# A change to a kernel

A Trainium2 kernel in raw Bass for eight cores. Each change is traced through the code before it is run; then its result is given, and at the end why.

## The inputs

From the reference program:

~~~python
kernel_name = 'mk_seq_postln_d1_jaxref_1024_29d540'
~~~

The reference program's inputs, by name, type and shape, before any split over the cores:

~~~text
L0_attn_x: float32 [1, 16384, 1024]
L0_attn_qkv_w: float32 [1024, 3072]
L0_attn_qkv_b: float32 [3072]
L0_attn_rq_w: float32 [1024, 256]
L0_attn_rq_b: float32 [256]
L0_attn_rkv_w: float32 [1024, 512]
L0_attn_rkv_b: float32 [512]
L0_attn_rout_w: float32 [256, 1024]
L0_attn_rout_b: float32 [1024]
L0_attn_out_w: float32 [1024, 1024]
L0_attn_out_b: float32 [1024]
L0_attn_gl_w: float32 [64, 1]
L0_attn_gr_w: float32 [64, 1]
L0_ffn_router_w: float32 [16, 1024]
L0_ffn_correction_bias: float32 [16]
L0_ffn_gate_w: float32 [16, 1024, 256]
L0_ffn_up_w: float32 [16, 1024, 256]
L0_ffn_down_w: float32 [16, 256, 1024]
L0_ffn_shared_gate_w: float32 [2048, 1024]
L0_ffn_shared_up_w: float32 [2048, 1024]
L0_ffn_shared_down_w: float32 [1024, 2048]
~~~

## The kernel

This version passes the check below. Parts that the changes do not touch are left out, as marked.

~~~python
import numpy as np
import concourse.bass as bass
import concourse.mybir as mybir
from concourse.alu_op_type import AluOpType as OP
from concourse.bass_utils import run_bass_kernel_spmd
from contextlib import ExitStack
F32 = mybir.dt.float32
BF16 = mybir.dt.bfloat16
I32 = mybir.dt.int32
U32 = mybir.dt.uint32
AF = mybir.ActivationFunctionType
AXX = mybir.AxisListType.X
NEGF = -1e9
NT = 79
def R3(a):
    return a.rearrange("(n p) m -> p n m", p=128)
INPUTS = [("x_all", [16384, 1024]), ("x_own", [2048, 1024]),
          ("x_halo", [128, 1024]), ("qkv_w", [1024, 3072]),
          ("rq_w", [1024, 256]), ("rkv_w", [1024, 512]),
          ("rout_w", [256, 1024]), ("out_w", [1024, 1024]),
          ("router_wT", [1024, 16]), ("wx_in", [128, 16, 6144]),
          ("gu_in", [128, 16, 2048]), ("sdw_in", [128, 16384]), ("ident_in", [128, 128]),
# ... lines 23 to 30 left out
SCRATCH = [("local_sp", [128, 8, 2048], BF16), ("y1_sp", [16, 128, 1024], F32),
           ("hs_sp", [16, 128, 16, 128], BF16),
           ("xs_sp", [NT * 128, 1024], BF16), ("ys_sp", [NT * 128, 1024], F32)]
CONSTS_SP = [("routbt", [128, 8]), ("latflag", [128, 16])]
CONSTS_GE = [("rep16", [16, 8, 128]), ("glgr", [128, 16, 16]), ("latmask", [128, 16, 64])]
# ... lines 36 to 40 left out
def declare(nc, ctx):
# ... lines 42 to 44 left out
    for nm, shp in INPUTS:
        k.d[nm] = nc.dram_tensor(nm, shp, F32, kind="ExternalInput").ap()
    for nm, shp, dt in SCRATCH:
        k.d[nm] = nc.dram_tensor(nm, shp, dt, kind="Internal").ap()
    k.d["out"] = nc.dram_tensor("out", [2048, 1024], F32, kind="ExternalOutput").ap()
    k.t = {}
    for nm, shp, dt in [("ident", [128, 128], BF16), ("corr", [128, 16], F32), ("epsv", [128, 1], F32),
                        ("routerw", [128, 8, 16], BF16), ("slotu", [128, 4, 16], U32),
                        ("wk", [128, 4, 16], F32)]:
        k.t[nm] = ctx.enter_context(nc.sbuf_tensor(nm, shp, dt))
    k.cc = ExitStack()
    for nm, shp in CONSTS_SP:
        k.t[nm] = k.cc.enter_context(nc.sbuf_tensor(nm, shp, F32))
    for nm, shp in CONSTS_GE:
        k.t[nm] = k.cc.enter_context(nc.sbuf_tensor(nm, shp, BF16))
    for nm, shp, dt in [("rq_sb", [128, 2, 2048], BF16), ("rk_bd", [128, 2, 2, 64], BF16),
                        ("rv_bd", [128, 2, 2, 64], BF16)]:
        k.t[nm] = k.cc.enter_context(nc.sbuf_tensor(nm, shp, dt))
    k.cp = ExitStack()
    for nm, shp in CONSTS_SP0:
        k.t[nm] = k.cp.enter_context(nc.sbuf_tensor(nm, shp, F32))
    for nm, shp in CONSTS_GE0:
        k.t[nm] = k.cp.enter_context(nc.sbuf_tensor(nm, shp, BF16))
    for nm, shp, dt in [("qb8", [128, 8], F32), ("rqb8", [128, 2], F32), ("pooledfm", [128, 8, 64], BF16)]:
        k.t[nm] = k.cp.enter_context(nc.sbuf_tensor(nm, shp, dt))
    k.sem = lambda nm: ctx.enter_context(nc.semaphore(nm))
    k.s_cst, k.s_gec, k.s_eps = k.sem("cst"), k.sem("gec"), k.sem("eps")
    k.s_rkvw, k.s_routw = k.sem("rkvw_ld"), k.sem("routw_ld")
    k.s_outw, k.s_routerw = k.sem("outw_ld"), k.sem("routerw_ld")
    k.s_locsp = k.sem("locsp")
    k.s_gu = [k.sem(f"gu_ld{i}") for i in range(4)]
    k.s_zfill = k.sem("zfill")
    k.lg_mm = k.sem("lg_mm")
    k.s_y1st = [k.sem(f"y1st{i}") for i in range(2)]
    return k
CST_ALL = 16 * (len(CONSTS_SP) + len(CONSTS_SP0) + 1)
GEC_ALL = 16 * (len(CONSTS_GE) + len(CONSTS_GE0) + 1)
ZFILL_ALL = 16 * 10
Y1ST_ALL = 16 * 8
KB = 1024
W0 = 229344 - 192 * KB
Y1BF_OFF = W0 + 48 * KB
GU_OFF = W0 + 80 * KB
Y1FM_OFF = W0 + 144 * KB
HST_OFF = W0 + 176 * KB
GU_GROUPS = [(0, 4), (4, 8), (8, 12), (12, 16)]
RN = 4
def proj_units(c):
    return (["q"] * 8 + (["kh"] * 8 + ["vh"] * 2 if c == 0 else []) + ["k"] * 8 + ["v"] * 8
            + ["rq"] * 2)
def pr_table():
    out, na, nd = [], 0, 0
    for c in range(4):
        for kind in proj_units(c):
            a, v = kind in ("q", "kh", "k", "rq"), kind in ("kh", "k", "vh", "v")
            na, nd = na + a, nd + v
            out.append((na if a else 0, nd if v else 0))
    for kind in ("a", "a", "a", "d", "d"):
        na, nd = na + (kind == "a"), nd + (kind == "d")
        out.append((na if kind == "a" else 0, nd if kind == "d" else 0))
    return out
def pr_base(c):
    return 0 if c == 0 else 36 + 26 * (c - 1)
def phase0(k):
    nc, d, t = k.nc, k.d, k.t
    c0 = ExitStack()
    S = lambda n, s, dt: c0.enter_context(nc.sbuf_tensor(n, s, dt))
    PS = lambda n, s, dt: c0.enter_context(nc.psum_tensor(n, s, dt))
# ... lines 113 to 147 left out
    PR = pr_table()
    act_to = lambda n: max(a for a, _ in PR[:n + 1])
    dve_to = lambda n: max(v for _, v in PR[:n + 1])
    ITER = 32 + 4
    def units_of(slot, i):
        if slot > 3:
            return []
        kinds = proj_units(slot)
        n = len(kinds)
        if slot == 0:
            return list(enumerate(kinds)) if i == 0 else []
        lo, hi = n * i // 32, n * (i + 1) // 32
        return [(j, kinds[j]) for j in range(lo, hi)] if i < 32 else []
    def gpsimd_p0(e):
        e.dma_start(out=xown[:], in_=R3(d["x_own"][0:512, :])).then_inc(s_xown, 16)
# ... lines 163 to 165 left out
        for nm_, _ in CONSTS_GE + CONSTS_GE0 + [("ident", 0)]:
# ... lines 167 to 171 left out
        for c in range(4):
# ... lines 173 to 178 left out
            if c == 3:
                e.wait_ge(s_xfm[1], 128)
                e.dma_start(out=rkvw, in_=R3(d["rkv_w"])).then_inc(k.s_rkvw, 16)
                e.dma_start(out=t["routerw"][:], in_=R3(d["router_wT"])).then_inc(k.s_routerw, 16)
            for j in range(0 if c == 0 else 16 * c + RN, min(64, 16 * c + 16 + RN)):
                if j >= RN:
                    e.wait_ge(pool_mm, j - RN + 1)
# ... lines 186 to 188 left out
        for nm_, _ in CONSTS_SP + CONSTS_SP0 + [("corr", 0)]:
            e.dma_start(out=t[nm_][:], in_=d[nm_ + "_in"]).then_inc(k.s_cst, 16)
        def turn(c):
            e.wait_ge(s_xown, 16 * (c + 1))
            if c >= 2:
                e.wait_ge(pr_mm, pr_base(c - 1))
            for tt in range(4):
                e.dma_start_transpose(out=xfm[c % 2][:, :, tt * 128:(tt + 1) * 128], in_=xown[:, tt, :]
                                      ).then_inc(s_xfm[c % 2], 16)
        def store(c):
            e.wait_ge(pv_ev, 32 * (c + 1))
            e.dma_start(out=d["local_sp"][:, :, c * 512:(c + 1) * 512], in_=local_sb[:]
                        ).then_inc(k.s_locsp, 16)
# ... lines 202 to 211 left out
    def tensor_p0(e):
        def free_pr(n):
            if n >= 2:
                a, v = PR[n - 2]
                if a:
                    e.wait_ge(pr_act, a)
                if v:
                    e.wait_ge(pr_dve, v)
        def pool_pair(j):
            e.wait_ge(s_ring[j % RN], 16 * (j // RN + 1))
            m0 = (j // 2) % 32
            for h in range(2):
                for b in range(2):
                    o = 64 * h + 32 * b
                    m = e.matmul(ps_pool[o:o + 32, :], zpool[:, 32 - m0:64 - m0],
                                 ring[:, j % RN, h, b * 512:(b + 1) * 512], start=(j == 0), stop=(j == 63))
            m.then_inc(pool_mm, 1)
        def mm8(n, out, lhs, rhs):
            free_pr(n)
            for kk in range(8):
                i = e.matmul(out, lhs(kk), rhs(kk), start=(kk == 0), stop=(kk == 7))
            i.then_inc(pr_mm, 1)
# ... lines 234 to 263 left out
        def scores(c, g):
            G = 32 * c + g
# ... lines 266 to 279 left out
        def turns(c, g):
            G = 32 * c + g
            if G >= 2:
                e.wait_ge(pT_ev, G - 1)
            e.wait_ge(nm, G + 1)
            for j in range(4):
                m = e.transpose(ps_bt[G % 2][:, j * 128:(j + 1) * 128],
                                pn_b[:, G % 3, j * 128:(j + 1) * 128], ident[:])
            m.then_inc(bt_mm, 1)
        def values(c, g):
            G = 32 * c + g
# ... lines 291 to 341 left out
    def scalar_p0(e):
# ... lines 343 to 372 left out
        def exps(c, g):
            G = 32 * c + g
            e.wait_ge(mx, G + 1)
            for hh in range(2):
                a = e.activation(out=p_b[:, G % 2, hh * 256:(hh + 1) * 256],
                                 in_=ps_sc[G % 2][:, hh * 256:(hh + 1) * 256], func=AF.Exp,
                                 bias=mn_sb[:, G % 4, hh:hh + 1], accum_out=ssum[:, G % 4, hh:hh + 1])
            a.then_inc(ex, 1)
        def take_values(c, g):
            G = 32 * c + g
            qt, f = divmod(g, 8)
            e.wait_ge(pv_mm, G + 1)
            if g == 0 and c >= 1:
                e.wait_ge(k.s_locsp, 16 * c)
            e.copy(out=local_sb[:, f, qt * 128:qt * 128 + 128], in_=ps_pv[:, 0:128]).then_inc(pv_ev, 1)
# ... lines 388 to 414 left out
    def vector_p0(e):
# ... lines 416 to 447 left out
        def tails(c):
            n = pr_base(c) - 1
            e.wait_ge(pr_act, act_to(n))
            e.wait_ge(pr_dve, dve_to(n))
            if c >= 2:
                e.wait_ge(sc_mm, 32 * (c - 2) + 8)
                e.wait_ge(pv_mm, 32 * (c - 2) + 8)
            e.tensor_copy(out=k_bd[c % 2][:, :, :, 0:128].rearrange("p a b x -> p (a b) x"),
                          in_=k_bd[(c - 1) % 2][:, :, :, 512:640].rearrange("p a b x -> p (a b) x"))
            e.tensor_copy(out=v_sb[c % 2][:, 0, :], in_=v_sb[(c - 1) % 2][:, 4, :]).then_inc(tail_cp, 1)
        def maxima(c, g):
            G = 32 * c + g
            e.wait_ge(sc_mm, G + 1)
            e.tensor_reduce(out=mn_sb[:, G % 4, :], in_=ps_sc[G % 2][:].rearrange("p (s x) -> p s x", s=2),
                            axis=AXX, op=OP.max, negate=True).then_inc(mx, 1)
        def norms(c, g):
            G = 32 * c + g
# ... lines 465 to 479 left out
        def take_turns(c, g):
            G = 32 * c + g
            e.wait_ge(bt_mm, G + 1)
            if G >= 2:
                e.wait_ge(pv_mm, G - 1)
            e.tensor_copy(out=pT_b[:, G % 2, :], in_=ps_bt[G % 2][:]).then_inc(pT_ev, 1)
# ... lines 486 to 522 left out
def gen_table():
    out, na, nd = [], 0, 0
    for c in range(4):
        for kind in ["d"] * 2 + ["a"] * 2 + ["a"] * 8 + ["a"] + ["d"] * 8:
            na, nd = na + (kind == "a"), nd + (kind == "d")
            out.append((na if kind == "a" else 0, nd if kind == "d" else 0))
    return out
GEN_CHUNK = 21
def phase1(k):
    nc, d, t = k.nc, k.d, k.t
    AT = lambda n, s, dt, off: nc.alloc_sbuf_tensor_at(n, s, dt, offset=off)
# ... lines 534 to 536 left out
    k.ps_lg = k.ctx.enter_context(nc.psum_tensor("ps_lg", [128, 512], F32))
    c1 = ExitStack()
    S = lambda n, s, dt: c1.enter_context(nc.sbuf_tensor(n, s, dt))
    PS = lambda n, s, dt: c1.enter_context(nc.psum_tensor(n, s, dt))
    outw = AT("outw", [128, 8, 1024], BF16, W0)
    localre = AT("localre", [128, 2, 8, 512], BF16, W0 + 16 * KB)
    remote = AT("remote", [128, 8, 512], BF16, W0 + 32 * KB)
    mixed = AT("mixed", [128, 8, 512], BF16, W0 + 40 * KB)
    xres = AT("xres", [128, 2, 1024], F32, HST_OFF)
    y0b = AT("y0b", [128, 2, 1024], F32, HST_OFF + 8 * KB)
    C = GU_OFF + 32 * KB
# ... lines 548 to 554 left out
    d_bf = AT("d_bf", [128, 2, 512], BF16, C + 28 * KB)
    zero = AT("zero", [128, 1024], BF16, C + 30 * KB)
    latout = S("latout", [128, 2, 512], BF16)
    lmax = S("lmax", [128, 2, 8], F32)
# ... lines 559 to 562 left out
    negm, lnv, rstd, nmr = (S(n, [128, 16], F32) for n in ("negm1", "lnv1", "rstd1", "nmr1"))
    assert nc.sbuf_base <= W0
    gen = [PS(f"gen{i}", [128, 512], F32) for i in range(3)]
    tr = [PS(f"tr1{i}", [128, 1024], BF16) for i in range(2)]
# ... lines 567 to 575 left out
    y1b_ok, y1f_ok, mix = k.sem("y1b_ok"), k.sem("y1f_ok"), k.sem("mix")
    z_ok = k.sem("z_ok")
    GEN = gen_table()
    act_of = lambda n: max(a for a, _ in GEN[:n + 1])
# ... lines 580 to 584 left out
    TR_ORDER = []
# ... lines 586 to 594 left out
    def gpsimd_p1(e):
        e.dma_start(out=routw[:], in_=R3(d["rout_w"])).then_inc(k.s_routw, 16)
        e.dma_start(out=outw[:], in_=R3(d["out_w"])).then_inc(k.s_outw, 16)
        for i, (j0, j1) in enumerate(GU_GROUPS[:2]):
            e.dma_start(out=k.gu[:, j0:j1].rearrange("p j a b x -> p j (a b x)"),
                        in_=d["gu_in"][:, j0:j1]).then_inc(k.s_gu[i], 16)
        e.wait_ge(s_outb, 16)
        for T in range(16):
            e.wait_ge(s_xres[T % 2], 16 * (T // 2 + 1))
            e.tensor_tensor(out=xres[:, T % 2, :], in0=xres[:, T % 2, :], in1=outbrep[:], op=OP.add
                            ).then_inc(xo, 1)
    def sync_p1(e):
        def load_local(c):
            if c >= 2:
                e.wait_ge(mix, 8 * (c - 1))
            e.dma_start(out=localre[:, c % 2], in_=d["local_sp"][:, :, c * 512:(c + 1) * 512]
                        ).then_inc(s_lre[c % 2], 16)
        def load_x(T):
            e.dma_start(out=xres[:, T % 2, :], in_=d["x_own"][T * 128:(T + 1) * 128, :]
                        ).then_inc(s_xres[T % 2], 16)
        load_local(0)
        e.dma_start(out=outbrep[:], in_=d["outbrep_in"]).then_inc(s_outb, 16)
        load_x(0)
        load_x(1)
        load_local(1)
        for T in range(16):
            if T in (2, 6):
                load_local(T // 4 + 2)
            if T + 2 < 16:
                e.wait_ge(y0, T + 1)
                load_x(T + 2)
            e.wait_ge(y1f_ok, T + 1)
            e.dma_start(out=d["y1_sp"][T], in_=y1f[:, T % 2, :]).then_inc(k.s_y1st[T % 2], 16)
        for s in k.s_y1st:
            e.wait_ge(s, Y1ST_ALL)
    def tensor_p1(e):
        def free_gen(n):
            if n >= 3:
                a, v = GEN[n - 3]
                if a:
                    e.wait_ge(gen_act, a)
                if v:
                    e.wait_ge(gen_dve, v)
        def free_tr(m):
            if m >= 2:
                e.wait_ge(tr_ev, m - 1)
        def lat_scores(c, p):
            n = g_sc(c, p)
            free_gen(n)
            o = gen[n % 3]
            mask = t["latmask"][:, 4 * c + 2 * p:4 * c + 2 * p + 2, :].unsqueeze(2).broadcast_to([128, 2, 4, 64])
            e.matmul(o[:], t["ident"][:], mask, start=True, stop=False)
            for q in range(2):
# ... lines 648 to 654 left out
        def lat_turns(c):
            m_ = tr_lat(c)
            free_tr(m_)
            for p in range(2):
                e.wait_ge(lnm, 2 * c + p + 1)
                for q in range(2):
                    for fh in range(2):
                        o = 512 * fh + 256 * p + 128 * q
                        m = e.transpose(tr[m_ % 2][:, o:o + 128],
                                        lpn[:, p, 4 * q + 2 * fh:4 * q + 2 * fh + 2, :].rearrange(
                                            "p a b -> p (a b)"), t["ident"][:])
            m.then_inc(tr_mm, 1)
        def lat_values(c):
            e.wait_ge(tr_ev, tr_lat(c) + 1)
            for fh in range(2):
                n = g_pv(c, fh)
                free_gen(n)
                e.matmul(gen[n % 3][:], t["rv_bd"][:, fh].rearrange("p a b -> p (a b)"), lpT[:, fh, :],
                         start=True, stop=True).then_inc(pv_mm, 1)
        def remotes(c, lo, hi):
            if lo == 0:
                e.wait_ge(gen_act, GEN[g_pv(c, 1)][0])
                if c == 0:
                    e.wait_ge(k.s_routw, 16)
            for of in range(lo, hi):
                n = g_ro(c, of)
                free_gen(n)
                for lc in range(2):
                    m = e.matmul(gen[n % 3][:], routw[:, lc, of * 128:(of + 1) * 128], latout[:, lc, :],
                                 start=(lc == 0), stop=(lc == 1))
                m.then_inc(ro_mm, 1)
        def gates(c):
            n = g_gz(c)
            e.wait_ge(gen_act, GEN[g_ro(c, 7)][0])
            e.wait_ge(s_lre[c % 2], 16 * (c // 2 + 1))
            free_gen(n)
            for f in range(8):
                e.matmul(gen[n % 3][0:16, :], t["glgr"][:, f, :], localre[:, c % 2, f, :],
                         start=(f == 0), stop=False)
            for f in range(8):
                m = e.matmul(gen[n % 3][0:16, :], t["glgr"][:, 8 + f, :], remote[:, f, :],
                             start=False, stop=(f == 7))
            m.then_inc(gz_mm, 1)
        def reps(c):
            e.wait_ge(gen_act, GEN[g_gz(c)][0])
            for f in range(8):
                n = g_rep(c, f)
                free_gen(n)
                e.matmul(gen[n % 3][:], t["rep16"][:, f, :], tf_sb[:], start=True, stop=True
                         ).then_inc(rep_mm, 1)
        def outs(T):
# ... lines 706 to 710 left out
            if T >= 1:
                e.wait_ge(y0, T)
            for nh in range(2):
                for cc in range(8):
                    m = e.matmul(ps_out[:, nh * 512:(nh + 1) * 512], mixed[:, cc, mt * 128:(mt + 1) * 128],
                                 outw[:, cc, nh * 512:(nh + 1) * 512], start=(cc == 0), stop=(cc == 7))
            m.then_inc(out_mm, 1)
        def turns(T):
            m_ = tr_y1(T)
            free_tr(m_)
            e.wait_ge(y1b_ok, T + 1)
            for c in range(8):
                m = e.transpose(tr[m_ % 2][:, c * 128:(c + 1) * 128], k.y1bf[:, T, c * 128:(c + 1) * 128],
                                t["ident"][:])
            m.then_inc(tr_mm, 1)
        def logits(T):
            e.wait_ge(tr_ev, tr_y1(T) + 1)
            if T == 0:
                e.wait_ge(k.s_routerw, 16)
            for c in range(8):
                m = e.matmul(k.ps_lg[:, T * 16:(T + 1) * 16], k.y1fm[:, c, T * 128:(T + 1) * 128],
                             t["routerw"][:, c, :], start=(c == 0), stop=(c == 7))
            m.then_inc(k.lg_mm, 1)
        for s in range(6):
            A, B = s < 4, 1 <= s < 5
# ... lines 736 to 770 left out
    def scalar_p1(e):
        def exps(c, p):
            e.wait_ge(gen_dve, GEN[g_sc(c, p)][1])
            e.activation(out=lsc[:, p], in_=lsc[:, p], func=AF.Exp).then_inc(lex, 1)
        def take_lat(c):
            m_ = tr_lat(c)
            e.wait_ge(tr_mm, m_ + 1)
            e.copy(out=lpT[:].rearrange("p a b -> p (a b)"), in_=tr[m_ % 2][:]).then_inc(tr_ev, 1)
            for fh in range(2):
                n = g_pv(c, fh)
                e.wait_ge(pv_mm, 2 * c + fh + 1)
                e.copy(out=latout[:, fh, :], in_=gen[n % 3][:]).then_inc(gen_act, 1)
        def remotes(c, lo, hi):
            for of in range(lo, hi):
                n = g_ro(c, of)
                e.wait_ge(ro_mm, 8 * c + of + 1)
                if of == 0 and c >= 1:
                    e.wait_ge(mix, 8 * c)
                e.activation(out=remote[:, of, :], in_=gen[n % 3][:], func=AF.Identity,
                             bias=t["routbt"][:, of:of + 1]).then_inc(gen_act, 1)
        def tanhs(c):
            e.wait_ge(gz_mm, c + 1)
            if c >= 1:
                e.wait_ge(rep_mm, 8 * c)
            e.activation(out=tf_sb[:], in_=gen[g_gz(c) % 3][0:16, :], func=AF.Tanh, scale=0.5
                         ).then_inc(gen_act, 1)
# ... lines 797 to 806 left out
                e.wait_ge(k.s_y1st[T % 2], 16 * (T // 2))
            e.activation(out=y1f[:, T % 2, :], in_=y0b[:, T % 2, :], func=AF.Identity,
                         scale=rstd[:, T:T + 1], bias=nmr[:, T:T + 1]).then_inc(y1f_ok, 1)
        def take(T):
            m_ = tr_y1(T)
            e.wait_ge(tr_mm, m_ + 1)
            e.copy(out=k.y1fm[:, :, T * 128:(T + 1) * 128], in_=tr[m_ % 2][:].rearrange(
                "p (n m) -> p n m", n=8)).then_inc(tr_ev, 1)
        e.wait_ge(k.s_eps, 1)
        e.wait_ge(z_ok, 1)
        for r in range(0, NT * 128, 1024):
            n = min(8, NT - r // 128)
            e.dma_start(out=d["xs_sp"][r:r + 128 * n].rearrange("(p n) m -> p n m", p=128),
                        in_=zero[:].unsqueeze(1).broadcast_to([128, n, 1024])).then_inc(k.s_zfill, 16)
        for s in range(6):
            A, B = s < 4, 1 <= s < 5
            c, T0 = s, 4 * (s - 1)
            if A:
                exps(c, 0)
                exps(c, 1)
            if s >= 2:
                norm(T0 - 1)
                take(T0 - 1)
# ... lines 830 to 845 left out
    def vector_p1(e):
        def lat_sub(c, p):
            L = 2 * c + p
            n = g_sc(c, p)
            ps = gen[n % 3][:].rearrange("p (a b) -> p a b", b=64)
            e.wait_ge(sc_mm, L + 1)
            e.tensor_reduce(out=lmax[:, p, :], in_=ps, axis=AXX, op=OP.max)
            e.drain()
            e.tensor_tensor(out=lsc[:, p], in0=ps, in1=lmax[:, p, :].unsqueeze(2).broadcast_to([128, 8, 64]),
                            op=OP.subtract).then_inc(gen_dve, 1)
        def lat_norm(c, p):
            L = 2 * c + p
# ... lines 858 to 870 left out
            e.tensor_tensor(out=lpn[:, p], in0=lsc[:, p],
                            in1=lsum[:, p, :].unsqueeze(2).broadcast_to([128, 8, 64]), op=OP.mult
                            ).then_inc(lnm, 1)
        def mixes(c):
# ... lines 875 to 908 left out
        def norm(T):
            e.wait_ge(ln, T + 1)
            e.tensor_scalar(out=k.y1bf[:, T, :], in0=y0b[:, T % 2, :], scalar1=rstd[:, T:T + 1],
                            scalar2=nmr[:, T:T + 1], op0=OP.mult, op1=OP.add).then_inc(y1b_ok, 1)
        e.memset(zero[:], 0.0).then_inc(z_ok, 1)
        for s in range(6):
            A, B = s < 4, 1 <= s < 5
# ... lines 916 to 939 left out
        blk.sync(sync_p1)
        blk.gpsimd(gpsimd_p1)
    c1.close()
    k.cc.close()
def ffn(k):
    nc, d, t = k.nc, k.d, k.t
    cf = ExitStack()
    AT = lambda n, s, dt, off: nc.alloc_sbuf_tensor_at(n, s, dt, offset=off)
    gu, y1bf, y1fm = k.gu, k.y1bf, k.y1fm
    wx = AT("wx", [128, 16, 6144], BF16, W0)
    hst = AT("hst", [128, 2, 16, 2, 128], BF16, HST_OFF)
    sdw = AT("sdw", [128, 16, 1024], BF16, W0)
    hsr = AT("hsr", [128, 4, 16, 128], BF16, W0 + 36 * KB)
    y1r = AT("y1r", [128, 4, 1024], F32, W0 + 52 * KB)
    cg = [AT(f"cg{i}", [128, 4, 1024], F32, W0 + 72 * KB + 16 * KB * i) for i in range(3)]
    L = 9472
    assert nc.sbuf_base <= L
    teo = AT("teo", [128, NT], I32, L)
    rstd, nmr, negm, lnv = (AT(n, [128, 16], F32, L + 320 + 64 * i)
                            for i, n in enumerate(("rstd", "nmr", "negm", "lnv")))
    bnst = AT("bnst", [128, 2, 12], F32, L + 576)
    mv = AT("mv", [128, 16, 2], F32, L + 672)
    L += 832
    yb = AT("yb", [128, 2, 1024], F32, L)
    xr = [AT(f"xr{i}", [128, 1024], BF16, L + 8192 + 2048 * i) for i in range(3)]
    xT = AT("xT", [128, 2, 8, 128], BF16, L + 14336)
    sg2 = AT("sg2", [128, 2, 256], BF16, L + 18432)
    h2 = AT("h2", [128, 2, 256], BF16, L + 19456)
    hT = AT("hT", [128, 2, 2, 128], BF16, L + 20480)
    assert L + 21504 <= W0
    sgs = AT("sgs", [128, 2, 512], BF16, L)
    rc = AT("rc", [128, 368], F32, L + 2048)
    tef = AT("tef", [128, NT], F32, L + 3520)
    endt = AT("endt", [128, 16], F32, L + 3840)
    lo = AT("lo", [128, 256], BF16, L + 3904)
    L += 4416
    sco, scor, sb, maskd = (AT(n, [128, 16, 16], F32, L + 1024 * i)
                            for i, n in enumerate(("sco", "scor", "sb", "maskd")))
    tmp = sco
    oh = AT("oh", [128, 4, 16, 16], F32, L + 4096)
# ... lines 980 to 982 left out
    gsum, cge, cgt, grank, gmask = (AT(n, [128, 16, 4], F32, L + 10752 + 256 * i)
                                    for i, n in enumerate(("gsum", "cge", "cgt", "grank", "gmask")))
    vals = AT("vals", [128, 16, 8], F32, L + 12032)
    idx = AT("idx", [128, 16, 8], U32, L + 12544)
    keepb = AT("keepb", [128, 16, 16], BF16, L + 13056)
    slotf = AT("slotf", [128, 4, 16], F32, L + 13568)
    tm, ne, ntl, st = (AT(n, [128, 16], F32, L + 13824 + 64 * i)
                       for i, n in enumerate(("tm", "ne", "ntl", "st")))
    ps = [cf.enter_context(nc.psum_tensor(f"ps{i}", [128, 512], F32)) for i in range(4)]
    tr = [cf.enter_context(nc.psum_tensor(f"tr{i}", [128, 1024], BF16)) for i in range(3)]
    psd = [[ps[0], ps[1]], [ps[2], ps[3]]]
    s_rc, s_lo, s_sdw = k.sem("rc_ld"), k.sem("lo_ld"), k.sem("sdw_ld")
    s_hst = [k.sem(f"hs_st{i}") for i in range(2)]
    s_scat = k.sem("scat")
    s_wx = [k.sem(f"wx_ld{i}") for i in range(16)]
    s_xr = [k.sem(f"xr{i}") for i in range(3)]
    s_ys = [k.sem(f"ys{i}") for i in range(2)]
    s_hsr = [k.sem(f"hsr{i}") for i in range(4)]
    s_y1r = [k.sem(f"y1r{i}") for i in range(4)]
    s_cg = [k.sem(f"cg{i}") for i in range(3)]
    s_o = [k.sem(f"out_st{i}") for i in range(4)]
    sco_ok, keep_ok, pos_mm, slot_ok, te_ok = (k.sem(n) for n in ("sco_ok", "keep_ok", "pos_mm", "slot_ok",
                                                                  "te_ok"))
    sg_mm, su_mm, ssilu, sh = (k.sem(n) for n in ("sg_mm", "su_mm", "ssilu", "sh"))
    xt_mm, gu_mm, ht_mm, dn_mm = (k.sem(n) for n in ("xt_mm", "gu_mm", "ht_mm", "dn_mm"))
    xt_ev, rsilu, hm, ht_ev = (k.sem(n) for n in ("xt_ev", "rsilu", "hm", "ht_ev"))
    yea, yed = k.sem("yea"), k.sem("yed")
    sd_mm, y2a, cgf, agg2, od = (k.sem(n) for n in ("sd_mm", "y2a", "cgf", "agg2", "od"))
    def gpsimd_f(e):
        e.dma_start(out=lo[:], in_=d["lo_in"]).then_inc(s_lo, 16)
        e.wait_ge(k.s_zfill, ZFILL_ALL)
        for i in (2, 3):
            j0, j1 = GU_GROUPS[i]
            e.dma_start(out=gu[:, j0:j1].rearrange("p j a b x -> p j (a b x)"),
                        in_=d["gu_in"][:, j0:j1]).then_inc(k.s_gu[i], 16)
        def load_expert(x):
            e.dma_start(out=wx[:, x], in_=d["wx_in"][:, x]).then_inc(s_wx[x], 16)
        for x in range(4):
            load_expert(x)
        e.wait_ge(slot_ok, 1)
        for T in range(16):
            for kk in range(4):
                e.indirect_dma_start(out=d["xs_sp"], in_=y1bf[:, T, :],
                                     out_offset=bass.IndirectOffsetOnAxis(
                                         ap=t["slotu"][:, kk, T:T + 1], axis=0),
                                     in_offset=None).then_inc(s_scat, 16)
        e.wait_ge(s_scat, 16 * 64)
        load_expert(4)
        load_expert(5)
        for x in range(6, 12):
            e.wait_ge(su_mm, 4 * (3 * (x - 6) + 1))
            load_expert(x)
        for s in s_hst:
            e.wait_ge(s, 16 * 4)
        for x in range(12, 16):
            load_expert(x)
        e.wait_ge(dn_mm, 66)
        for g in range(4):
            e.dma_start(out=sdw[:, 4 * g:4 * g + 4].rearrange("p a b -> p (a b)"),
                        in_=d["sdw_in"][:, 4096 * g:4096 * g + 4096]).then_inc(s_sdw, 16)
        e.wait_ge(dn_mm, NT)
        e.wait_ge(s_ys[0], 16 * 40)
        e.wait_ge(s_ys[1], 16 * 39)
        for T in range(16):
            if T >= 3:
                e.wait_ge(cgf, T - 2)
            for kk in range(4):
                e.indirect_dma_start(out=cg[T % 3][:, kk, :], out_offset=None, in_=d["ys_sp"],
                                     in_offset=bass.IndirectOffsetOnAxis(
                                         ap=t["slotu"][:, kk, T:T + 1], axis=0)
                                     ).then_inc(s_cg[T % 3], 16)
    def sync_f(e):
# ... lines 1055 to 1061 left out
        def load_x(i):
            if i >= 3:
                e.wait_ge(xt_mm, i - 2)
            e.dma_start(out=xr[i % 3][:], in_=d["xs_sp"][i * 128:(i + 1) * 128, :]
                        ).then_inc(s_xr[i % 3], 16)
        def store_y(i):
            e.wait_ge(yea, i + 1)
            e.wait_ge(yed, i + 1)
            e.dma_start(out=d["ys_sp"][i * 128:(i + 1) * 128, :], in_=yb[:, i % 2, :]
                        ).then_inc(s_ys[i % 2], 16)
        def load_hidden(T):
            e.dma_start(out=hsr[:, T % 4], in_=d["hs_sp"][T]).then_inc(s_hsr[T % 4], 16)
        def load_y1(T):
            e.dma_start(out=y1r[:, T % 4, :], in_=d["y1_sp"][T]).then_inc(s_y1r[T % 4], 16)
        e.wait_ge(s_scat, 16 * 64)
        e.wait_ge(te_ok, 1)
        for i in range(3):
            load_x(i)
        for i in range(NT):
            if i + 3 < NT:
                load_x(i + 3)
            if i >= 3:
                store_y(i - 3)
            if i == 74:
                e.wait_ge(dn_mm, 69)
                for T in range(4):
                    load_hidden(T)
                    load_y1(T)
        for i in range(NT - 3, NT):
            store_y(i)
        for T in range(16):
# ... lines 1093 to 1103 left out
    def tensor_f(e):
        def places():
            e.wait_ge(s_lo, 16)
            e.wait_ge(keep_ok, 1)
            kb = keepb[:].rearrange("p a b -> p (a b)")
            e.matmul(k.ps_lg[:, 0:256], lo[:, 128:256], kb, start=True, stop=True)
            e.matmul(k.ps_lg[:, 256:512], lo[:, 0:128], kb, start=True, stop=False)
            for s in range(1, 16):
                m = e.matmul(k.ps_lg[:, 256 + 16 * s:512], lo[:, 128:256], kb[:, 0:256 - 16 * s],
                             start=False, stop=(s == 15))
            m.then_inc(pos_mm, 1)
        def gate_up(n):
            j, b = divmod(n, 4)
            if n >= 2:
                e.wait_ge(ssilu, n - 1)
            for c in range(8):
                m = e.matmul(ps[n % 2][:], gu[:, j, 0, c, :], y1fm[:, c, b * 512:(b + 1) * 512],
                             start=(c == 0), stop=(c == 7))
            m.then_inc(sg_mm, 1)
            if n >= 2:
                e.wait_ge(sh, n - 1)
            for c in range(8):
                m = e.matmul(ps[2 + n % 2][:], gu[:, j, 1, c, :], y1fm[:, c, b * 512:(b + 1) * 512],
                             start=(c == 0), stop=(c == 7))
            m.then_inc(su_mm, 1)
        firsts = {4 * j0: g for g, (j0, _) in enumerate(GU_GROUPS)}
        for n in range(64):
            if n in firsts:
                e.wait_ge(k.s_gu[firsts[n]], 16)
            if n == 13:
                places()
            gate_up(n)
        flat = wx[:].rearrange("p a b -> p (a b)")
        def expert_base(name, i):
            reg = e.alloc_register(f"{name}{i}")
            e.reg_load(reg, teo[0:1, i:i + 1])
            off = e.snap(reg, min_val=0, max_val=15 * 6144)
            e.free_register(reg)
            return off
        def expert_matmul(out, x, off, at, start, stop):
            o = off + at
            m = e.matmul(out, x, flat[:, bass.DynSlice(o, 512)], start=start, stop=stop)
            if at > 0:
                e.free_register(e.lower_val(o))
            e.free_register(e.lower_val(o * 2))
            e.free_register(e.lower_val(o * 2 + W0))
            return m
        def x_transposes(i):
            e.wait_ge(s_xr[i % 3], 16 * (i // 3 + 1))
            if i >= 2:
                e.wait_ge(xt_ev, i - 1)
            for c in range(8):
                m = e.transpose(tr[i % 2][:, c * 128:(c + 1) * 128], xr[i % 3][:, c * 128:(c + 1) * 128],
                                t["ident"][:])
            m.then_inc(xt_mm, 1)
        def expert_gate_up(i):
            off = expert_base("gate_up_expert", i)
            if i < 16:
                e.wait_ge(s_wx[i], 16)
            if i == 0:
                e.wait_ge(ssilu, 64)
                e.wait_ge(sh, 64)
            if i >= 2:
                e.wait_ge(hm, i - 1)
            e.wait_ge(xt_ev, i + 1)
            for c in range(8):
                m = expert_matmul(ps[i % 2][:], xT[:, i % 2, c, :], off, 512 * c, c == 0, c == 7)
            m.then_inc(gu_mm, 1)
            e.free_register(off.val)
        def h_transposes(i):
            e.wait_ge(hm, i + 1)
            if i >= 1:
                e.wait_ge(ht_ev, i)
            for c in range(2):
                m = e.transpose(tr[2][:, c * 128:(c + 1) * 128], h2[:, i % 2, c * 128:(c + 1) * 128],
                                t["ident"][:])
            m.then_inc(ht_mm, 1)
        def expert_down(i):
            off = expert_base("down_expert", i)
            if i >= 1:
                e.wait_ge(yea, i)
                e.wait_ge(yed, i)
            e.wait_ge(ht_ev, i + 1)
            for nh in range(2):
                for c in range(2):
                    m = expert_matmul(ps[2 + nh][:], hT[:, i % 2, c, :], off, 4096 + c * 1024 + nh * 512,
                                      c == 0, c == 1)
            m.then_inc(dn_mm, 1)
            e.free_register(off.val)
        e.wait_ge(te_ok, 1)
        x_transposes(0)
        for i in range(NT + 2):
            if i + 1 < NT:
                x_transposes(i + 1)
            if i < NT:
                expert_gate_up(i)
            if 1 <= i <= NT:
                h_transposes(i - 1)
            if i >= 2:
                expert_down(i - 2)
        e.wait_ge(s_sdw, 64)
        e.wait_ge(hm, NT)
        e.wait_ge(yea, NT)
        e.wait_ge(yed, NT)
        for T in range(16):
            e.wait_ge(s_hsr[T % 4], 16 * (T // 4 + 1))
            if T >= 2:
                e.wait_ge(y2a, T - 1)
            for nh in range(2):
                for c in range(16):
                    m = e.matmul(psd[T % 2][nh][:], hsr[:, T % 4, c, :], sdw[:, c, nh * 512:(nh + 1) * 512],
                                 start=(c == 0), stop=(c == 15))
            m.then_inc(sd_mm, 1)
    def scalar_f(e):
# ... lines 1218 to 1220 left out
        for n in range(64):
            e.wait_ge(sg_mm, n + 1)
            if n >= 2:
                e.wait_ge(sh, n - 1)
            e.activation(out=sgs[:, n % 2, :], in_=ps[n % 2][:], func=AF.Silu).then_inc(ssilu, 1)
        def take_x(i):
            e.wait_ge(xt_mm, i + 1)
            if i >= 2:
                e.wait_ge(gu_mm, i - 1)
            e.copy(out=xT[:, i % 2].rearrange("p n m -> p (n m)"), in_=tr[i % 2][:]).then_inc(xt_ev, 1)
        def expert_silu(i):
            e.wait_ge(gu_mm, i + 1)
            if i >= 2:
                e.wait_ge(hm, i - 1)
            e.activation(out=sg2[:, i % 2, :], in_=ps[i % 2][:, 0:256], func=AF.Silu).then_inc(rsilu, 1)
        take_x(0)
        for i in range(NT + 2):
            if i + 1 < NT:
                take_x(i + 1)
            if i < NT:
                expert_silu(i)
            if i >= 2:
                j = i - 2
                e.wait_ge(dn_mm, j + 1)
                if j >= 2:
                    e.wait_ge(s_ys[j % 2], 16 * (j // 2))
                e.copy(out=yb[:, j % 2, 0:512], in_=ps[2][:]).then_inc(yea, 1)
        for T in range(16):
            e.wait_ge(agg2, T + 1)
# ... lines 1250 to 1259 left out
    def vector_f(e):
        def hidden(n):
            j, b = divmod(n, 4)
            e.wait_ge(ssilu, n + 1)
            e.wait_ge(su_mm, n + 1)
            if n % 8 == 0 and n >= 16:
                e.wait_ge(s_hst[(n // 8) % 2], 16 * (n // 16))
            e.tensor_tensor(out=hst[:, (j // 2) % 2, 4 * b:4 * b + 4, j % 2, :],
                            in0=sgs[:, n % 2, :].rearrange("p (a b) -> p a b", a=4),
                            in1=ps[2 + n % 2][:].rearrange("p (a b) -> p a b", a=4),
                            op=OP.mult).then_inc(sh, 1)
        def spread(a, axis):
            return a.unsqueeze(axis).broadcast_to([128, 16, 16])
        def scores():
            e.wait_ge(sco_ok, 1)
# ... lines 1275 to 1278 left out
            sb4 = sb[:].rearrange("p t (g e) -> p t g e", e=4)
            for pi, (i, j) in enumerate([(0, 1), (0, 2), (0, 3), (1, 2), (1, 3), (2, 3)]):
                e.tensor_tensor(out=prs[:, :, pi, :], in0=sb4[:, :, :, i], in1=sb4[:, :, :, j], op=OP.add)
            e.drain()
# ... lines 1283 to 1287 left out
        def groups():
            for gi in range(4):
                gs = gsum[:, :, gi:gi + 1].broadcast_to([128, 16, 4])
                e.tensor_tensor(out=cge[:], in0=gsum[:], in1=gs, op=OP.is_ge)
                e.tensor_tensor(out=cgt[:], in0=gsum[:], in1=gs, op=OP.is_gt)
# ... lines 1293 to 1296 left out
                elif gi == 3:
                    e.tensor_reduce(out=gr, in_=cge[:, :, 0:3], axis=AXX, op=OP.add)
                else:
                    e.tensor_reduce(out=gr, in_=cge[:, :, 0:gi], axis=AXX, op=OP.add)
                    e.tensor_reduce(out=tm[:], in_=cgt[:, :, gi + 1:4], axis=AXX, op=OP.add)
# ... lines 1302 to 1375 left out
        def slots():
            for kk in range(4):
                e.tensor_tensor(out=tmp[:], in0=oh[:, kk], in1=slot[:], op=OP.mult)
                e.drain()
                e.tensor_reduce(out=slotf[:, kk, :], in_=tmp[:], axis=AXX, op=OP.add)
                e.drain()
            e.tensor_copy(out=t["slotu"][:], in_=slotf[:]).then_inc(slot_ok, 1)
# ... lines 1383 to 1395 left out
        ROUTE = {1: scores, 3: groups, 5: masked, 7: chosen, 10: weights, 14: starts, 15: slots,
# ... lines 1397 to 1401 left out
        for i in range(NT + 2):
# ... lines 1403 to 1415 left out
            if i >= 2:
                j = i - 2
                e.wait_ge(dn_mm, j + 1)
                if j >= 2:
                    e.wait_ge(s_ys[j % 2], 16 * (j // 2))
                e.tensor_copy(out=yb[:, j % 2, 512:1024], in_=ps[3][:]).then_inc(yed, 1)
        for T in range(16):
            y = y1r[:, T % 4, :]
# ... lines 1424 to 1451 left out
def build():
    nc = bass.Bass("TRN2", target_bir_lowering=False, dynamic_dma_scratch_size=8192)
    with ExitStack() as ctx:
        k = declare(nc, ctx)
        phase0(k)
        phase1(k)
        ffn(k)
    return nc
def _host_consts():
    NEG = np.float32(NEGF)
# ... lines 1462 to 1485 left out
def make_in_maps(inputs):
# ... lines 1487 to 1500 left out
    wx = np.ascontiguousarray(np.concatenate(
        [np.concatenate([gate, up], 3).transpose(2, 0, 1, 3).reshape(128, 16, 4096),
         dn.transpose(2, 0, 1, 3).reshape(128, 16, 2048)], 2))
# ... lines 1504 to 1508 left out
    base = {
# ... lines 1510 to 1531 left out
        "rvb_in": np.ascontiguousarray(
            np.tile(f32c(inputs["L0_attn_rkv_b"])[256:][None, :], (128, 1))),
        "routbt_in": np.ascontiguousarray(
            f32c(inputs["L0_attn_rout_b"]).reshape(8, 128).T),
        "outbrep_in": np.ascontiguousarray(
            np.tile(f32c(inputs["L0_attn_out_b"])[None, :], (128, 1))),
        "vbrep_in": np.ascontiguousarray(np.tile(qkv_b[2048:][None, :], (128, 1))),
        "corr_in": np.ascontiguousarray(
            np.tile(f32c(inputs["L0_ffn_correction_bias"])[None, :], (128, 1))),
    }
    NEG = np.float32(NEGF)
# ... lines 1543 to 1566 left out
def kernel(**inputs):
    in_maps = make_in_maps(inputs)
    nc = build()
    res = run_bass_kernel_spmd(nc, in_maps, core_ids=list(range(8)))
    out = np.concatenate([r["out"] for r in res.results], axis=0)
    return out.reshape(1, 16384, 1024).astype(np.float32)
~~~

## The check

Each version is built for the chip and then run in the instruction-level simulator with its race detector on. The run must end, and the outputs must be finite and agree with the reference within bounds. A version can fail by a data race, a semaphore race, a deadlock, NaN or inf, wrong values, a read of memory that it has not written, or a refusal by the build. The simulator fills memory that was never written with NaN and refuses most reads of bytes that still belong to an earlier tile.

## Change 1, to the kernel above

~~~diff
--- before.py
+++ after.py
@@ -79,7 +79,7 @@
     return k
 CST_ALL = 16 * (len(CONSTS_SP) + len(CONSTS_SP0) + 1)
 GEC_ALL = 16 * (len(CONSTS_GE) + len(CONSTS_GE0) + 1)
-ZFILL_ALL = 16 * 10
+ZFILL_ALL = 16 * 16
 Y1ST_ALL = 16 * 8
 KB = 1024
 W0 = 229344 - 192 * KB
@@ -617,7 +617,13 @@
         load_x(0)
         load_x(1)
         load_local(1)
+        def fill(T):
+            r, n = 640 * T, min(5, NT - 5 * T)
+            e.dma_start(out=d["xs_sp"][r:r + 128 * n].rearrange("(p n) m -> p n m", p=128),
+                        in_=zero[:].unsqueeze(1).broadcast_to([128, n, 1024])).then_inc(k.s_zfill, 16)
+        e.wait_ge(z_ok, 1)
         for T in range(16):
+            fill(T)
             if T in (2, 6):
                 load_local(T // 4 + 2)
             if T + 2 < 16:
@@ -813,11 +819,6 @@
             e.copy(out=k.y1fm[:, :, T * 128:(T + 1) * 128], in_=tr[m_ % 2][:].rearrange(
                 "p (n m) -> p n m", n=8)).then_inc(tr_ev, 1)
         e.wait_ge(k.s_eps, 1)
-        e.wait_ge(z_ok, 1)
-        for r in range(0, NT * 128, 1024):
-            n = min(8, NT - r // 128)
-            e.dma_start(out=d["xs_sp"][r:r + 128 * n].rearrange("(p n) m -> p n m", p=128),
-                        in_=zero[:].unsqueeze(1).broadcast_to([128, n, 1024])).then_inc(k.s_zfill, 16)
         for s in range(6):
             A, B = s < 4, 1 <= s < 5
             c, T0 = s, 4 * (s - 1)
@@ -947,6 +948,7 @@
     AT = lambda n, s, dt, off: nc.alloc_sbuf_tensor_at(n, s, dt, offset=off)
     gu, y1bf, y1fm = k.gu, k.y1bf, k.y1fm
     wx = AT("wx", [128, 16, 6144], BF16, W0)
+    wxs = [AT(f"wxs{i}", [128, 15 * 6144 + 512], BF16, W0 + 1024 * i) for i in range(12)]
     hst = AT("hst", [128, 2, 16, 2, 128], BF16, HST_OFF)
     sdw = AT("sdw", [128, 16, 1024], BF16, W0)
     hsr = AT("hsr", [128, 4, 16, 128], BF16, W0 + 36 * KB)
@@ -1133,20 +1135,16 @@
             if n == 13:
                 places()
             gate_up(n)
-        flat = wx[:].rearrange("p a b -> p (a b)")
-        def expert_base(name, i):
-            reg = e.alloc_register(f"{name}{i}")
+        base = {}
+        def load_base(i):
+            reg = e.alloc_register(f"tile_expert{i}")
             e.reg_load(reg, teo[0:1, i:i + 1])
-            off = e.snap(reg, min_val=0, max_val=15 * 6144)
+            base[i] = e.snap(reg, min_val=0, max_val=15 * 6144)
             e.free_register(reg)
-            return off
-        def expert_matmul(out, x, off, at, start, stop):
-            o = off + at
-            m = e.matmul(out, x, flat[:, bass.DynSlice(o, 512)], start=start, stop=stop)
-            if at > 0:
-                e.free_register(e.lower_val(o))
-            e.free_register(e.lower_val(o * 2))
-            e.free_register(e.lower_val(o * 2 + W0))
+        def expert_matmul(out, x, i, at, start, stop):
+            off = base[i]
+            m = e.matmul(out, x, wxs[at // 512][:, bass.DynSlice(off, 512)], start=start, stop=stop)
+            e.free_register(e.lower_val(off * 2 + (W0 + 2 * at)))
             return m
         def x_transposes(i):
             e.wait_ge(s_xr[i % 3], 16 * (i // 3 + 1))
@@ -1157,7 +1155,6 @@
                                 t["ident"][:])
             m.then_inc(xt_mm, 1)
         def expert_gate_up(i):
-            off = expert_base("gate_up_expert", i)
             if i < 16:
                 e.wait_ge(s_wx[i], 16)
             if i == 0:
@@ -1167,9 +1164,8 @@
                 e.wait_ge(hm, i - 1)
             e.wait_ge(xt_ev, i + 1)
             for c in range(8):
-                m = expert_matmul(ps[i % 2][:], xT[:, i % 2, c, :], off, 512 * c, c == 0, c == 7)
+                m = expert_matmul(ps[i % 2][:], xT[:, i % 2, c, :], i, 512 * c, c == 0, c == 7)
             m.then_inc(gu_mm, 1)
-            e.free_register(off.val)
         def h_transposes(i):
             e.wait_ge(hm, i + 1)
             if i >= 1:
@@ -1179,21 +1175,23 @@
                                 t["ident"][:])
             m.then_inc(ht_mm, 1)
         def expert_down(i):
-            off = expert_base("down_expert", i)
             if i >= 1:
                 e.wait_ge(yea, i)
                 e.wait_ge(yed, i)
             e.wait_ge(ht_ev, i + 1)
             for nh in range(2):
                 for c in range(2):
-                    m = expert_matmul(ps[2 + nh][:], hT[:, i % 2, c, :], off, 4096 + c * 1024 + nh * 512,
+                    m = expert_matmul(ps[2 + nh][:], hT[:, i % 2, c, :], i, 4096 + c * 1024 + nh * 512,
                                       c == 0, c == 1)
             m.then_inc(dn_mm, 1)
-            e.free_register(off.val)
+            e.free_register(e.lower_val(base[i] * 2))
+            e.free_register(base[i].val)
         e.wait_ge(te_ok, 1)
+        load_base(0)
         x_transposes(0)
         for i in range(NT + 2):
             if i + 1 < NT:
+                load_base(i + 1)
                 x_transposes(i + 1)
             if i < NT:
                 expert_gate_up(i)
~~~

### Trace

1. The diff, hunk by hunk.
 - `ZFILL_ALL` goes from 160 to 256.
 - `sync_p1` gains `fill(T)`, a wait on `z_ok`, and one fill per trip T = 0..15. It reads `zero`, writes `xs_sp` and increments `k.s_zfill`.
 - `scalar_p1` loses its wait on `z_ok` and its ten zero fills.
 - `ffn` gains `wxs`, twelve SBUF names at `W0 + 1024 * i`, each [128, 92672] BF16.
 - `expert_base` becomes `load_base(i)`, one register load per tile kept in `base[i]`. `expert_matmul` now indexes `wxs[at // 512]` by `off` and frees one lowered address.
 - `expert_gate_up` drops its load and its free. `expert_down` drops its load, and frees `base[i] * 2` and `base[i].val` at the end.
 - The tile loop calls `load_base(0)`, then `load_base(i + 1)` ahead of `x_transposes(i + 1)`.

2. Fill coverage. `r, n = 640 * T, min(5, NT - 5 * T)`. T = 0 gives rows 0 to 639 with n = 5. T = 7 starts at 4480 with n = 5. T = 15 gives r = 9600 and n = min(5, 4) = 4, hence rows 9600 to 10111. `xs_sp` has 79 * 128 = 10112 rows, so every row is written exactly once. With p = 128 the destination is [128, n, 1024], matching the broadcast source. The repeated source is harmless here; the DMA page of the Trainium skill says that a source may repeat (a broadcast), and warns about destinations that repeat an element.

3. Fill count. Sixteen DMAs at 16 each give 256, which equals `ZFILL_ALL = 16 * 16`. The old loop made ten (9 of 8 tiles, then 7), or 160. Does any partial count get awaited, given that concurrent DMAs share the semaphore? The printed wait, `e.wait_ge(k.s_zfill, ZFILL_ALL)` in `gpsimd_f`, needs the complete total, so no mixture of early engine completions can satisfy it.

4. Lifetime of `zero`. It lies at C + 30 KB = GU_OFF + 62 KB, that is W0 + 142 to W0 + 144 KB. The fills now come late, up to T = 15, and may still be in flight when the ffn phase starts. Who overwrites those bytes?
 - `gu` is 16 * 2048 * 2 = 64 KB. Phase 1 loads only groups 0 and 1, j = 0..7, the first 32 KB. Groups 2 and 3 cover the upper half including `zero`, and they are issued after the 256 wait.
 - Expert 11 covers W0 + 132 to W0 + 144 KB and is loaded later on that same gpsimd stream.
 - `y1fm` begins at W0 + 144 KB, just past it.
 The wait in `gpsimd_f` closes all of these.

5. `xs_sp` order. The scatters follow the 256 wait in gpsimd's program. `load_x` on sync waits `s_scat` at 16 * 64, so it is ordered after the scatters and, through gpsimd, after the fills. The move to the SP queue relies on no queue order.

6. Could the sync engine stall? `e.wait_ge(z_ok, 1)` is met by vector's `e.memset(zero[:], 0.0).then_inc(z_ok, 1)`, printed ahead of its stage loop and so independent of sync. `load_local(0)`, `load_x(0)`, `load_x(1)` and `load_local(1)` are already issued. A fill has no wait of its own, so trips 0, 2 and 15 only issue one more DMA before their existing waits. On scalar, the removed `z_ok` wait guarded its fills; the printed `exps` has its own `gen_dve` wait, and `k.s_eps` stays. Part of `scalar_p1` is left out, but no printed scalar instruction touches `zero`.

7. `wxs` space. 15 * 6144 + 512 = 92672 elements, 185344 bytes. Entry 11 starts at W0 + 11264 and ends at W0 + 196608. W0 = 229344 - 196608 = 32736, so the end is 229344, the same byte where `wx` ends (16 * 6144 * 2 = 196608). The overlap with `wx` is deliberate, of the same kind as `sdw` over `wx`.

8. Index arithmetic. Gate-up uses at = 0, 512, ..., 3584, indices 0 to 7. Down uses 4096 + c * 1024 + nh * 512, so 4096, 4608, 5120, 5632, indices 8 to 11. The address is W0 + 1024 * (at / 512) + 2 * off = W0 + 2 * at + 2 * off, and the old one was (off + at) * 2 + W0. For expert 15 the top slice is 92160 + 512 = 92672, the tensor width, so the bound holds exactly.

9. Who writes the bytes read as `wxs`? `load_expert(x)` writes them under `wx`. Do the names separate the accesses? They denote the same physical addresses, and a raw fixed-address allocation has no tile release. Tile i < 16 waits `s_wx[i]` on PE before its gate-up; by the last of these all experts are covered. Down for tile i follows gate-up for tile i on PE. The waits have not moved, and the later `sdw` overwrite still waits `dn_mm` 66. The assignment of tiles to experts is in omitted lines and unchanged.

10. Register loading time. `load_base(0)` comes after `e.wait_ge(te_ok, 1)`, as all later ones do. `teo` is 79 * 4 = 316 bytes at L, below `rstd` at L + 320, so its contents stay for the later loads. Tile 0 is loaded before the loop, and tile i + 1 at trip i up to 78; gate-up(i) and down(i - 2) always find their entry.

11. Register lifetime. At trip i the live bases are i - 2, i - 1, i and i + 1. `off * 2` is live for i - 2, i - 1 and i, with one temporary full address: eight or so instead of about four. Is that bounded? Down(i - 2) frees both of its registers each trip, and trips 79 and 80 free tiles 77 and 78. The full address is freed after every matmul by `e.lower_val(off * 2 + (W0 + 2 * at))`, whose constant equals the tensor's start address. No `off + at` node exists now, so its free goes away correctly.

12. Could a cached `off * 2` be stale? Each `base[i]` is a separate snap, is never rewritten while live, and its doubled value is freed before the base itself. The code is unrolled, so no branch skips a lowering. Whether the builder matches the freed expression with the one it lowered rests on the form `o * 2 + W0`, which the new line keeps with a different constant. The Trainium skill does not say more about it.

13. Weighing. No step gave a fault. The riskiest new access is the late read of `zero` beneath `gu` groups 2 and 3, closed by `e.wait_ge(k.s_zfill, ZFILL_ALL)` at 256. The residual doubt is register allocation in the builder. The forecast is that the version passes.

Verdict before the run: it passes the check (chance of passing: 87 in 100).

### Result

The version read memory that it had not written, or went out of bounds.

~~~text
RuntimeError: Attempt to read data for sbuf tensor wxs0_7909 (id: 81) accessed memory that's potentially conflicting with
  - wx_7908 (line 948, 
~~~

## Trying a fix

The message, cut off after `(line 948,`, says that a read through `wxs0` met memory that conflicts with `wx`, the tensor allocated on line 948. `load_expert(x)` writes the weights under `wx`, while `expert_matmul` now reads them as `wxs[at // 512]`. `wxs0` is the name for at = 0, the first slice of gate-up. No write ever goes through a `wxs` name, so its bytes still belong to `wx`; the semaphores cannot cure that. Step 9 took equal addresses to be enough. The line adding `wxs` and the indexing through it set this off. `sdw` differs, since it is written under its own name before it is read. A repair has to read through `wx` for all twelve offsets. Loading through `wxs` instead would create further overlapping owners, so the read is the place.

~~~diff
--- before.py
+++ after.py
@@ -949,5 +949,4 @@
     gu, y1bf, y1fm = k.gu, k.y1bf, k.y1fm
     wx = AT("wx", [128, 16, 6144], BF16, W0)
-    wxs = [AT(f"wxs{i}", [128, 15 * 6144 + 512], BF16, W0 + 1024 * i) for i in range(12)]
     hst = AT("hst", [128, 2, 16, 2, 128], BF16, HST_OFF)
     sdw = AT("sdw", [128, 16, 1024], BF16, W0)
@@ -1136,4 +1135,5 @@
                 places()
             gate_up(n)
+        flat = wx[:].rearrange("p a b -> p (a b)")
         base = {}
         def load_base(i):
@@ -1143,7 +1143,10 @@
             e.free_register(reg)
         def expert_matmul(out, x, i, at, start, stop):
-            off = base[i]
-            m = e.matmul(out, x, wxs[at // 512][:, bass.DynSlice(off, 512)], start=start, stop=stop)
-            e.free_register(e.lower_val(off * 2 + (W0 + 2 * at)))
+            o = base[i] + at
+            m = e.matmul(out, x, flat[:, bass.DynSlice(o, 512)], start=start, stop=stop)
+            if at > 0:
+                e.free_register(e.lower_val(o))
+            e.free_register(e.lower_val(o * 2))
+            e.free_register(e.lower_val(o * 2 + W0))
             return m
         def x_transposes(i):
@@ -1185,5 +1188,4 @@
                                       c == 0, c == 1)
             m.then_inc(dn_mm, 1)
-            e.free_register(e.lower_val(base[i] * 2))
             e.free_register(base[i].val)
         e.wait_ge(te_ok, 1)
~~~

Every weight read now names `wx`, which the loads write, at the same addresses as before. The single register load per tile and the sixteen fills on sync stay. Up to four bases are live beside three temporary values, which are freed after each matmul in the form the passing kernel used, so the register total should stay bounded. The risk left is a fault in the late fills that the refused read hid; the wait for 256 appears to cover it. Chance of passing: 90 in 100.

The patched version passed the check.

The run confirms that reading through `wx` removes the refusal, but the weight reads go to the same addresses behind the same waits as in change 1, so the patch only quiets the check; the patched version was not run on a chip. It keeps the sixteen fills and `load_base`, but gives up the `wxs` addressing with one temporary address per matmul. "would create further overlapping owners" is too strong: the twelve 512-column pieces are disjoint, so each could be loaded under the name that reads it. For the same reason a repair does not strictly have to read through `wx`.

## Why change 1 failed

The rule that decides the case is the check's own: most reads, this matmul's among them, are refused while their bytes still belong to another tensor, whatever the equal addresses and the semaphores say. It comes from the check's description and the message, and the passing run agrees with it. Before the change `flat` was a rearranged view of `wx`, so each weight read kept its writer's name.

On a chip the refused read would probably fetch the right weights: `W0 + 1024 * i` plus `2 * off` is the old address, and the `s_wx` waits remained. So only the checker objects here; a chip run of this version is not run.

The trace in hindsight. Step 9 went wrong. It asked the right question, "Do the names separate the accesses?", and answered "a raw fixed-address allocation has no tile release". That assumed byte ownership is tracked only for tiles with a release; the refusal fell on two raw allocations.

Step 7 made the same slip by calling the overlap "of the same kind as `sdw` over `wx`", without asking which name writes the bytes first.

Step 12 left open whether the builder matches the freed expression, and the message reports nothing against it. The patched version returns to the older form, so its run does not settle that point for the new line. Step 13 summed up with "No step gave a fault" and named the late read of `zero` the riskiest new access. The riskiest was the read through `wxs` of bytes written as `wx`, and the doubt it kept, register allocation, was not what failed. The patched version kept the late fills and passed. The recounts of fills, 10112 rows, 256 and 92672 elements stand.

To carry over. When a change adds a fixed-address tensor over bytes of another, check that the bytes it reads were last written through the new name; equal addresses and correct semaphores do not satisfy this simulator's ownership check.
